# A change to a kernel

A Trainium2 kernel in Tile for eight cores. Each change is traced through the code before it is run; then its result is given, and at the end why.

## The inputs

From the reference program:

~~~python
kernel_name = 'mk_audio_tower_d1_tok_audfeat1024_r4_910d22'
~~~

The reference program's inputs, by name, type and shape, before any split over the cores:

~~~text
x: bfloat16 [32, 250, 256]
L0_tok_ln_gamma: bfloat16 [512]
L0_tok_ln_beta: bfloat16 [512]
L0_tok_W: bfloat16 [256, 512]
L0_tok_b: bfloat16 [256]
L0_attn_W_q: bfloat16 [256, 256]
L0_attn_W_k: bfloat16 [256, 256]
L0_attn_W_v: bfloat16 [256, 256]
L0_attn_b_q: bfloat16 [256]
L0_attn_b_k: bfloat16 [256]
L0_attn_b_v: bfloat16 [256]
L0_ffn_shared_up: bfloat16 [1024, 256]
L0_ffn_shared_gate: bfloat16 [1024, 256]
L0_ffn_shared_down: bfloat16 [256, 1024]
L0_ffn_routed_up: bfloat16 [7, 1024, 256]
L0_ffn_routed_gate: bfloat16 [7, 1024, 256]
L0_ffn_routed_down: bfloat16 [7, 256, 1024]
L0_ffn_router_w: bfloat16 [7, 256]
~~~

## The kernel

This version passes the check below.

~~~python
from concourse import bass, mybir
from concourse.dve_ops import TENSOR_TENSOR_REDUCE
from concourse.masks import make_identity
F32 = mybir.dt.float32
BF = mybir.dt.bfloat16
F16 = mybir.dt.float16
I32 = mybir.dt.int32
ACT = mybir.ActivationFunctionType
ALU = mybir.AluOpType
AX = mybir.AxisListType
CORES = ("core_a", "core_b", "hbm")
NB, T, D, FI, E, DFF = 4, 125, 256, 512, 7, 1024
TOK = NB * T
SL = 2 * TOK
GROUP = [list(range(8))]
GROUPS = [[7], [0, 1], [2, 3, 4], [5, 6]]
def input_shard_spec():
    return {
        "x": (CORES, None, None),
        "L0_ffn_shared_gate": (CORES, None),
        "L0_ffn_shared_up": (CORES, None),
        "L0_ffn_shared_down": (None, CORES),
        "L0_ffn_routed_gate": (None, CORES, None),
        "L0_ffn_routed_up": (None, CORES, None),
        "L0_ffn_routed_down": (None, None, CORES),
    }
def two(ap):
    return ap.rearrange("p (j t) -> p j t", j=2)
def kernel(tc, ins, outs):
    nc = tc.nc
    with (
        tc.sbuf_pool(name="const", bufs=1) as cp,
        tc.sbuf_pool(name="work", bufs=2) as wp,
        tc.psum_pool(name="psum", bufs=1) as pp,
    ):
        k = Kernel(tc, nc, ins, outs[0], cp, wp, pp)
        with tc.manual_schedule(engines={nc.tensor.engine, nc.scalar.engine, nc.vector.engine}):
            with tc.sbuf_pool(name="early", bufs=1) as ep:
                k.front(ep)
                k.gather()
            with tc.sbuf_pool(name="late", bufs=1, reuse_waits="tile") as lp:
                k.ffn(lp)
class Kernel:
    def __init__(self, tc, nc, ins, out, cp, wp, pp):
        self.tc, self.nc, self.ins, self.out = tc, nc, ins, out
        self.cp, self.wp, self.pp = cp, wp, pp
    def bank(self, shape, dt, tag="g"):
        return self.pp.tile(shape, dt, name=tag, tag=tag, bufs=4 if tag == "g" else 2)
    def front(self, ep):
        nc, ins, cp, wp, tc = self.nc, self.ins, self.cp, self.wp, self.tc
        zero = ep.tile([128, 512], BF, name="zero")
        nc.vector.memset(zero[:], 0.0)
        xt = ep.tile([T, NB, FI], BF, name="xt")
        wtok = ep.tile([128, 2, FI], BF, name="wtok")
        for b in range(NB):
            nc.sync.dma_start(out=xt[:, b, :], in_=ins["x"][b].rearrange("(t r) c -> t (r c)", r=2))
        gb = cp.tile([8, 128], BF, name="gb")
        rows = cp.tile([16, 128], BF, name="rows")
        nc.scalar.dma_start(out=wtok[:], in_=ins["L0_tok_W"].rearrange("(k p) f -> p k f", p=128))
        nc.scalar.dma_start(out=gb[0:4, :], in_=ins["L0_tok_ln_gamma"].rearrange("(c p) -> c p", p=128))
        nc.scalar.dma_start(out=gb[4:8, :], in_=ins["L0_tok_ln_beta"].rearrange("(c p) -> c p", p=128))
        nc.scalar.preload_act_table_set("natural_log_exp_and_others")
        ident = self.ident = cp.tile([128, 128], BF, name="ident")
        make_identity(nc, ident[:])
        eps = cp.tile([128, 1], F32, name="eps")
        nc.gpsimd.memset(eps[:], 1e-5)
        ones = cp.tile([1, 128], BF, name="ones")
        nc.gpsimd.memset(ones[:], 1.0)
        btok = cp.tile([1, D], BF, name="btok")
        nc.gpsimd.dma_start(out=btok[:], in_=ins["L0_tok_b"].rearrange("(o d) -> o d", o=1))
        nc.gpsimd.dma_start(out=rows[0:2, :], in_=ins["L0_attn_b_q"].rearrange("(c p) -> c p", p=128))
        nc.gpsimd.dma_start(out=rows[2:16, :], in_=ins["L0_ffn_router_w"].rearrange("e (c p) -> (e c) p", p=128))
        bv = cp.tile([T, D], BF, name="bv")
        nc.gpsimd.dma_start(out=bv[:], in_=ins["L0_attn_b_v"].rearrange("(o d) -> o d", o=1).broadcast_to([T, D]))
        wq = ep.tile([128, 2, D], BF, name="wq")
        wk = ep.tile([128, 2, D], BF, name="wk")
        wv = ep.tile([128, 2, D], BF, name="wv")
        gn = ep.tile([128, 8, D], BF, name="gn")
        un = ep.tile([128, 8, D], BF, name="un")
        dn = ep.tile([128, 2, 8, 128], BF, name="dn")
        nc.sync.dma_start(out=gn[:, 7, :], in_=ins["L0_ffn_shared_gate"][:, :])
        nc.sync.dma_start(out=un[:, 7, :], in_=ins["L0_ffn_shared_up"][:, :])
        nc.sync.dma_start(out=dn[:, :, 7, :], in_=ins["L0_ffn_shared_down"].rearrange("(k p) f -> p k f", p=128))
        nc.sync.dma_start(out=wq[:], in_=ins["L0_attn_W_q"].rearrange("(k p) f -> p k f", p=128))
        nc.sync.dma_start(out=wk[:], in_=ins["L0_attn_W_k"].rearrange("(k p) f -> p k f", p=128))
        nc.sync.dma_start(out=wv[:], in_=ins["L0_attn_W_v"].rearrange("(k p) f -> p k f", p=128))
        for a, b in ((0, 2), (2, 7)):
            nc.sync.dma_start(out=gn[:, a:b, :], in_=ins["L0_ffn_routed_gate"][a:b].rearrange("e p h -> p e h"))
            nc.sync.dma_start(out=un[:, a:b, :], in_=ins["L0_ffn_routed_up"][a:b].rearrange("e p h -> p e h"))
            for k in range(2):
                nc.sync.dma_start(out=dn[:, k, a:b, :], in_=ins["L0_ffn_routed_down"][a:b, k * 128:(k + 1) * 128, :].rearrange("e p f -> p e f"))
        mine = self.mine = [ep.tile([128, len(g), 768], BF, name=f"mine{i}") for i, g in enumerate(GROUPS)]
        full = self.full = [cp.tile([128, 8, len(g), 768], BF, name=f"full{i}") for i, g in enumerate(GROUPS)]
        self.w = {e: full[i][:, :, j, :] for i, g in enumerate(GROUPS) for j, e in enumerate(g)}
        junk = self.pp.tile([128, 512], F32, name="junk", tag="acc1")
        def warm(n):
            for _ in range(n):
                nc.tensor.matmul(junk[:], zero[:, 0:128], zero[:], start=True, stop=True)
        halves = []
        def wtrans(e):
            i, j = next((i, g.index(e)) for i, g in enumerate(GROUPS) if e in g)
            p = self.pp.tile([128, 768], BF, name="wt", tag="acc0")
            for k in range(2):
                nc.tensor.transpose(p[:, k * 128:(k + 1) * 128], gn[:, e, k * 128:(k + 1) * 128], ident[:])
            for k in range(2):
                nc.tensor.transpose(p[:, 256 + k * 128:256 + (k + 1) * 128], un[:, e, k * 128:(k + 1) * 128], ident[:])
            for k in range(2):
                nc.tensor.transpose(p[:, 512 + k * 128:512 + (k + 1) * 128], dn[:, k, e, :], ident[:])
            for h in range(2):
                halves.append(lambda h=h: nc.scalar.copy(mine[i][:, j, h * 384:(h + 1) * 384], p[:, h * 384:(h + 1) * 384]))
        def evac(n=1):
            for _ in range(n):
                halves.pop(0)()
        def stats(src, mv, j, name):
            st = wp.tile([T, 6], F32, name=name + "st")
            nc.vector.bn_stats(st[:], src)
            return lambda: nc.vector.bn_aggr(mv[:, j, :], st[:])
        def rsqrt(mv, name):
            r = wp.tile([T, 2], F32, name=name + "rs")
            nc.scalar.activation(r[:], mv[:, :, 1], ACT.Ln, bias=eps[0:T, :])
            nc.scalar.activation(r[:], r[:], ACT.Exp, scale=-0.5)
            return r
        def normalise(dst, src, mv, r, j):
            nc.vector.tensor_scalar(dst, src, mv[:, j, 0:1], r[:, j:j + 1], ALU.subtract, ALU.mult)
        h1 = self.h2 = cp.tile([T, NB, D], F32, name="h1")
        hnT = ep.tile([128, 2, TOK], BF, name="hnT")
        xn = [ep.tile([T, 2, FI], BF, name=f"xn{g}") for g in range(2)]
        hn = [x[:, :, 0:D] for x in xn]
        xnT = [ep.tile([128, 4, 2, T], BF, name=f"xnT{g}") for g in range(2)]
        mv1 = [wp.tile([T, 2, 2], F32, name=f"mv1{g}") for g in range(2)]
        mv2 = [wp.tile([T, 2, 2], F32, name=f"mv2{g}") for g in range(2)]
        mv3 = [wp.tile([T, 2, 2], F32, name=f"mv3{g}") for g in range(2)]
        wtT = ep.tile([128, 4, D], BF, name="wtT")
        wtg = ep.tile([128, 4, D], BF, name="wtg")
        colf = cp.tile([128, 4], F32, name="colf")
        colb = cp.tile([128, 4], BF, name="colb")
        brow = cp.tile([1, D], BF, name="brow")
        S = [slice(2 * g * T, (2 * g + 2) * T) for g in range(2)]
        B2 = [slice(2 * g, 2 * g + 2) for g in range(2)]
        def x_transpose(g):
            p = self.bank([128, 4, 2, T + 1], BF)
            for j in range(2):
                for c in range(4):
                    nc.tensor.transpose(p[:, c, j, 0:T], xn[g][:, j, c * 128:(c + 1) * 128], ident[0:T, 0:T])
                (nc.scalar.copy if j else nc.vector.tensor_copy)(xnT[g][:, :, j, :], p[:, :, j, 0:T])
        def project(g):
            q = self.bank([T, 2, D], F32)
            for j in range(2):
                for c in range(4):
                    nc.tensor.matmul(q[:, j, :], xnT[g][:, c, j, :], wtg[:, c, :], start=(c == 0), stop=False)
                nc.tensor.matmul(q[:, j, :], ones[:, 0:T], brow[:], start=False, stop=True)
                nc.scalar.activation(h1[:, 2 * g + j, :], q[:, j, :], ACT.Relu)
        def hn_transpose(g):
            p = self.bank([128, 2, 2, T + 1], BF)
            for c in range(2):
                for j in range(2):
                    nc.tensor.transpose(p[:, c, j, 0:T], hn[g][:, j, c * 128:(c + 1) * 128], ident[0:T, 0:T])
            nc.vector.tensor_copy(two(hnT[:, 0, S[g]]), p[:, 0, :, 0:T])
            nc.scalar.copy(two(hnT[:, 1, S[g]]), p[:, 1, :, 0:T])
        qT = ep.tile([128, 2, TOK], BF, name="qT")
        kT = ep.tile([128, 2, TOK], BF, name="kT")
        bqs = cp.tile([128, 2], BF, name="bqs")
        rwt = cp.tile([128, 14], BF, name="rwt")
        self.rw = rwt[:].rearrange("p (e c) -> p c e", c=2)
        vt = ep.tile([T, NB, D], BF, name="vt")
        pe = ep.tile([T, NB, T], BF, name="pe")
        peT = ep.tile([T, NB, T], BF, name="peT")
        nmax = cp.tile([T, NB], F32, name="nmax")
        rinv = cp.tile([T, NB], F32, name="rinv")
        onec = cp.tile([128, 1], BF, name="onec")
        nc.gpsimd.memset(onec[:], 1.0)
        hn3 = self.hn3 = cp.tile([T, NB, D], F16, name="hn3")
        hn3T = self.hn3T = cp.tile([128, 2, TOK], BF, name="hn3T")
        ident16 = self.ident16 = cp.tile([128, 128], F16, name="ident16")
        nc.gpsimd.tensor_copy(ident16[:], ident[:])
        def qk(g):
            pk = self.bank([128, 2, 2 * T], F32)
            pq = self.bank([128, 2, 2 * T], F32)
            for p, w in ((pk, wk), (pq, wq)):
                for m in range(2):
                    for k in range(2):
                        nc.tensor.matmul(p[:, m, :], w[:, k, m * 128:(m + 1) * 128], hnT[:, k, S[g]], start=(k == 0), stop=(k == 1))
            nc.scalar.copy(kT[:, :, S[g]], pk[:])
            nc.vector.tensor_scalar(qT[:, :, S[g]], pq[:], 0.0625, None, ALU.mult)
        def values(g):
            p = self.bank([T, 2, D], F32, "m")
            for j in range(2):
                b = 2 * g + j
                for k in range(2):
                    nc.tensor.matmul(p[:, j, :], hnT[:, k, b * T:(b + 1) * T], wv[:, k, :], start=(k == 0), stop=(k == 1))
            return lambda: nc.scalar.copy(vt[:, B2[g], :], p[:])
        def scores(g):
            sp = self.bank([T, 2, T], F32)
            for j in range(2):
                b = 2 * g + j
                kb = slice(b * T, (b + 1) * T)
                for k in range(2):
                    nc.tensor.matmul(sp[:, j, :], bqs[:, k:k + 1].broadcast_to([128, T]), kT[:, k, kb], start=(k == 0), stop=False)
                for k in range(2):
                    nc.tensor.matmul(sp[:, j, :], qT[:, k, kb], kT[:, k, kb], start=False, stop=(k == 1))
            nc.vector.tensor_reduce(nmax[:, B2[g]], sp[:], axis=AX.X, op=ALU.max, negate=True)
            for j in range(2):
                b = 2 * g + j
                nc.scalar.activation(pe[:, b, :], sp[:, j, :], ACT.Exp, bias=nmax[:, b:b + 1])
        def probs(g):
            p = self.bank([T, 2, T + 1], BF)
            for j in range(2):
                nc.tensor.transpose(p[:, j, 0:T], pe[:, 2 * g + j, :], ident[0:T, 0:T])
            nc.vector.tensor_copy(peT[:, B2[g], :], p[:, :, 0:T])
        def attend(g):
            z = self.bank([T, 2], F32, "m")
            p = self.bank([T, 2, D], F32)
            for j in range(2):
                nc.tensor.matmul(z[:, j:j + 1], peT[:, 2 * g + j, :], onec[0:T, :], start=True, stop=True)
            nc.vector.reciprocal(rinv[:, B2[g]], z[:])
            for j in range(2):
                b = 2 * g + j
                nc.tensor.matmul(p[:, j, :], peT[:, b, :], vt[:, b, :], start=True, stop=True)
            fs = []
            for j in range(2):
                b = 2 * g + j
                nc.vector.scalar_tensor_tensor(h1[:, b, :], p[:, j, :], rinv[:, b:b + 1], h1[:, b, :], ALU.mult, ALU.add)
            for j in range(2):
                fs.append(stats(h1[:, 2 * g + j, :], mv3[g], j, "c"))
            for f in fs:
                f()
            return rsqrt(mv3[g], "c")
        def ln3(g, r):
            for j in range(2):
                b = 2 * g + j
                normalise(hn3[:, b, :], h1[:, b, :], mv3[g], r, j)
        def hn3_transpose(g):
            p = self.bank([128, 2, 2, T + 1], F16)
            for j in range(2):
                for c in range(2):
                    nc.tensor.transpose(p[:, c, j, 0:T], hn3[:, 2 * g + j, c * 128:(c + 1) * 128], ident16[0:T, 0:T])
            nc.vector.tensor_copy(two(hn3T[:, 0, S[g]]), p[:, 0, :, 0:T])
            nc.scalar.copy(two(hn3T[:, 1, S[g]]), p[:, 1, :, 0:T])
        warm(5)
        wp2 = []
        for h in range(2):
            p = self.bank([128, 2, D], BF)
            for c in range(2):
                for k in range(2):
                    nc.tensor.transpose(p[:, c, k * 128:(k + 1) * 128], wtok[:, k, (2 * h + c) * 128:(2 * h + c + 1) * 128], ident[:])
            wp2.append(p)
        rp = self.bank([128, 8], BF, "m")
        nc.tensor.transpose(rp[:], gb[:], ident[0:8, 0:8])
        a0 = stats(xt[:, 0, :], mv1[0], 0, "a")
        a1 = stats(xt[:, 1, :], mv1[0], 1, "a")
        a0()
        a1()
        nc.scalar.copy(wtT[:, 0:2, :], wp2[0][:])
        r = rsqrt(mv1[0], "a")
        a0 = stats(xt[:, 2, :], mv1[1], 0, "a")
        nc.vector.tensor_copy(colf[:], rp[:, 0:4])
        nc.vector.tensor_copy(colb[:], rp[:, 4:8])
        a0()
        for j in range(2):
            normalise(xn[0][:, j, :], xt[:, j, :], mv1[0], r, j)
        stats(xt[:, 3, :], mv1[1], 1, "a")()
        nc.scalar.copy(wtT[:, 2:4, :], wp2[1][:])
        for c in range(2):
            nc.scalar.activation(wtg[:, c, :], wtT[:, c, :], ACT.Copy, scale=colf[:, c:c + 1])
        for c in range(2, 4):
            nc.gpsimd.tensor_scalar(wtg[:, c, :], wtT[:, c, :], colf[:, c:c + 1], None, ALU.mult)
        warm(2)
        x_transpose(0)
        bp = self.bank([1, D], F32, "m")
        nc.tensor.matmul(bp[:], ones[:, 0:1], btok[:], start=True, stop=False)
        for c in range(4):
            nc.tensor.matmul(bp[:], colb[:, c:c + 1], wtT[:, c, :], start=False, stop=(c == 3))
        r = rsqrt(mv1[1], "a")
        nc.scalar.copy(brow[:], bp[:])
        for j in range(2):
            normalise(xn[1][:, j, :], xt[:, 2 + j, :], mv1[1], r, j)
        wtrans(7)
        project(0)
        x_transpose(1)
        evac(2)
        rp = self.bank([128, 16], BF, "m")
        nc.tensor.transpose(rp[:], rows[:], ident[0:16, 0:16])
        a0 = stats(h1[:, 0, :], mv2[0], 0, "b")
        a1 = stats(h1[:, 1, :], mv2[0], 1, "b")
        a0()
        a1()
        nc.vector.tensor_scalar(bqs[:], rp[:, 0:2], 0.0625, None, ALU.mult)
        nc.vector.tensor_copy(rwt[:], rp[:, 2:16])
        project(1)
        r = rsqrt(mv2[0], "b")
        for j in range(2):
            normalise(hn[0][:, j, :], h1[:, j, :], mv2[0], r, j)
        a0 = stats(h1[:, 2, :], mv2[1], 0, "b")
        a1 = stats(h1[:, 3, :], mv2[1], 1, "b")
        wtrans(0)
        hn_transpose(0)
        a0()
        a1()
        r = rsqrt(mv2[1], "b")
        evac(2)
        for j in range(2):
            normalise(hn[1][:, j, :], h1[:, 2 + j, :], mv2[1], r, j)
        qk(0)
        v0 = values(0)
        for b in range(NB):
            nc.gpsimd.tensor_add(h1[:, b, :], h1[:, b, :], bv[:])
        hn_transpose(1)
        v0()
        scores(0)
        wtrans(1)
        qk(1)
        probs(0)
        v1 = values(1)
        evac(2)
        scores(1)
        v1()
        r = attend(0)
        wtrans(2)
        probs(1)
        ln3(0, r)
        evac(2)
        r = attend(1)
        hn3_transpose(0)
        wtrans(3)
        nc.scalar.preload_act_table_set("silu_and_others")
        ln3(1, r)
        hn3_transpose(1)
        evac(2)
        self.wtrans, self.evac = wtrans, evac
    def gather(self):
        tc, mine, full = self.tc, self.mine, self.full
        self.router()
        for e in range(4, E):
            self.wtrans(e)
            self.evac(2)
        with tc.collective(replica_groups=GROUP, shared_outs=[f[:] for f in full], sems=len(GROUPS)) as cc:
            for i in range(len(GROUPS)):
                cc.remote_dma_broadcast_einops(full[i][:], mine[i][:], remote_sem=cc.sems[i], repeat="R p e f -> S p R e f")
            for i in range(len(GROUPS)):
                cc.wait_inc(cc.sems[i], 16, acquire=[full[i][:]])
    def router(self):
        nc, cp = self.nc, self.cp
        lp = self.bank([T, NB, E], F32, "m")
        for b in range(NB):
            for k in range(2):
                nc.tensor.matmul(lp[:, b, :], self.hn3T[:, k, b * T:(b + 1) * T], self.rw[:, k, :], start=(k == 0), stop=(k == 1))
        iot = cp.tile([T, 2, NB, E], F32, name="iot")
        nc.gpsimd.iota(iot[:], pattern=[[0, 2], [0, NB], [1, E]], base=0, channel_multiplier=0, allow_small_or_imprecise_dtypes=True)
        lg = cp.tile([T, NB, 8], F32, name="lg")
        nc.gpsimd.memset(lg[:, :, E:], -3.0e38)
        nc.vector.tensor_copy(lg[:, :, 0:E], lp[:])
        mx = cp.tile([T, NB, 8], F32, name="mx")
        ix = cp.tile([T, NB, 8], mybir.dt.uint32, name="ix")
        for b in range(NB):
            nc.vector.max(mx[:, b, :], lg[:, b, :])
        for b in range(NB):
            nc.vector.max_index(ix[:, b, :], mx[:, b, :], lg[:, b, :])
        top = ix[:, :, 0:2].rearrange("p b i -> p i b").unsqueeze(3).broadcast_to([T, 2, NB, E])
        oh = self.oh = cp.tile([T, 2, NB, E], F32, name="oh")
        lt = cp.tile([T, 2, NB, E], F32, name="lt")
        mk = self.mk = cp.tile([T, NB, E], BF, name="mk")
        cm = self.cm = cp.tile([T, NB, E], BF, name="cm")
        nc.vector.tensor_tensor(oh[:], iot[:], top, ALU.is_equal)
        nc.vector.tensor_tensor(lt[:], iot[:], top, ALU.is_gt)
        nc.vector.tensor_tensor(mk[:], oh[:, 0], oh[:, 1], ALU.add)
        nc.vector.tensor_tensor(cm[:], lt[:, 0], lt[:, 1], ALU.add)
        ld = self.ld = cp.tile([T, NB, E], F32, name="ld")
        nc.vector.tensor_tensor(ld[:], lg[:, :, 0:E], mx[:, :, 0:1].broadcast_to([T, NB, E]), ALU.subtract)
        self.th = cp.tile([T, NB, E], F32, name="th")
    def slots_pe(self):
        nc = self.nc
        mk, cm = self.mk, self.cm
        sl = self.sl = self.bank([T, NB, E], F32, "m")
        nc.tensor.matmul(sl[:], self.upper[0:T, 0:T], mk[:], start=True, stop=False)
        for b in range(3):
            nc.tensor.matmul(sl[:, b + 1:, :], self.allone[0:T, 0:T], mk[:, b:b + 1, :].broadcast_to([T, 3 - b, E]), start=False, stop=False, skip_group_check=True)
        for b in range(NB):
            nc.tensor.matmul(sl[:], self.allone[0:T, 0:T], cm[:, b:b + 1, :].broadcast_to([T, NB, E]), start=False, stop=(b == 3))
        cn = self.cn = self.bank([T, 2, E], F32, "m")
        for i, src in enumerate((mk, cm)):
            for b in range(NB):
                nc.tensor.matmul(cn[:, i, :], self.allone[0:T, 0:T], src[:, b, :], start=(b == 0), stop=(b == 3))
    def ffn(self, lp):
        tc, nc, cp, wp, pp = self.tc, self.nc, self.cp, self.wp, self.pp
        allone = self.allone = cp.tile([128, 128], BF, name="allone")
        nc.gpsimd.memset(allone[:], 1.0)
        upper = self.upper = cp.tile([128, 128], BF, name="upper")
        nc.gpsimd.affine_select(upper[:], allone[:], pattern=[[1, 128]], compare_op=ALU.is_gt, fill=0.0, base=0, channel_multiplier=-1)
        slots16 = cp.tile([T, SL], F16, name="slots16")
        nc.gpsimd.iota(slots16[:], pattern=[[1, SL]], base=0, channel_multiplier=0, allow_small_or_imprecise_dtypes=True)
        slotid = cp.tile([T, 8], F32, name="slotid")
        nc.gpsimd.iota(slotid[:], pattern=[[T, 8]], base=0, channel_multiplier=1, allow_small_or_imprecise_dtypes=True)
        xg = cp.tile([128, 2, SL + TOK], BF, name="xg")
        nc.gpsimd.memset(xg[:, :, SL:], 0.0)
        yt = [cp.tile([128, 2, TOK], BF, name=f"yt{i}") for i in range(2)]
        for t in yt:
            nc.gpsimd.memset(t[:], 0.0)
        acc = [pp.tile([T, 2, D], F32, name=f"acc{g}", tag=f"acc{g}") for g in range(2)]
        P = cp.tile([T, NB, SL], F16, name="P")
        sb = cp.tile([T, 2, TOK], F16, name="sb")
        s12 = cp.tile([T, 2, NB], F32, name="s12")
        s16 = cp.tile([T, 2, NB], F16, name="s16")
        cnt = cp.tile([1, 2, 8], I32, name="cnt")
        rng = cp.tile([T, 2, E], F32, name="rng")
        hbufs = [cp.tile([128, 8, TOK], BF, name="hs0"), lp.tile([128, 8, TOK], BF, name="hs1")]
        def slots_dve():
            nc.vector.memset(cnt[:], 1)
            tmp = cp.tile([T, 2, NB, E], F32, name="tmp")
            nc.vector.tensor_tensor(tmp[:], self.oh[:], self.sl[:].unsqueeze(1).broadcast_to([T, 2, NB, E]), ALU.mult)
            nc.vector.reduce_sum(s12[:], tmp[:], axis=AX.X)
            nc.vector.tensor_copy(s16[:], s12[:])
            nc.vector.tensor_scalar(cnt[:, 0, 0:E], self.cn[0:1, 0, :], 1.0, None, ALU.max)
            nc.vector.tensor_copy(cnt[:, 1, 0:E], self.cn[0:1, 1, :])
            nc.vector.tensor_copy(rng[:, 0, :], self.cn[:, 1, :])
            nc.vector.tensor_tensor(rng[:, 1, :], self.cn[:, 0, :], rng[:, 0, :], ALU.add)
        pq = [wp.tile([T, TOK], F16, name=f"pq{i}", bufs=1) for i in range(2)]
        def build_p(h, b):
            c = slice(h * TOK, (h + 1) * TOK)
            q = pq[b % 2]
            nc.vector.tensor_scalar(q[:], slots16[:, c], s12[:, 0, b:b + 1], None, ALU.is_equal)
            nc.vector.tensor_scalar(P[:, b, c], slots16[:, c], s12[:, 1, b:b + 1], None, ALU.is_equal)
            if b % 2:
                for x in (b - 1, b):
                    nc.vector.tensor_tensor(P[:, x, c], P[:, x, c], pq[x % 2][:], ALU.add)
        def bcast_slots():
            for i in range(2):
                p = self.bank([T, NB, T], F32, "m")
                for b in range(NB):
                    nc.tensor.matmul(p[:, b, :], s16[:, i, b:b + 1].broadcast_to([T, T]), self.ident16[0:T, 0:T], start=True, stop=True)
                nc.scalar.copy(sb[:, i, :], p[:].rearrange("p b t -> p (b t)"))
        def dispatch(h):
            for d in range(2):
                p = self.bank([128, TOK], F32, "m")
                for b in range(NB):
                    nc.tensor.matmul(p[:], self.hn3[:, b, d * 128:(d + 1) * 128], P[:, b, h * TOK:(h + 1) * TOK], start=(b == 0), stop=(b == 3))
                nc.scalar.copy(xg[:, d, h * TOK:(h + 1) * TOK], p[:])
        w = self.w[7]
        hs = hbufs[0]
        def sgate(r):
            g = self.bank([128, TOK], F32)
            u = self.bank([128, TOK], F32)
            for k in range(2):
                nc.tensor.matmul(g[:], w[:, r, k * 128:(k + 1) * 128], self.hn3T[:, k, :], start=(k == 0), stop=(k == 1))
            for k in range(2):
                nc.tensor.matmul(u[:], w[:, r, 256 + k * 128:256 + (k + 1) * 128], self.hn3T[:, k, :], start=(k == 0), stop=(k == 1))
            s = wp.tile([128, TOK], BF, name="s")
            v = wp.tile([128, TOK], BF, name="v")
            nc.scalar.activation(s[:], g[:], ACT.Silu)
            nc.scalar.copy(v[:], u[:])
            nc.vector.tensor_tensor(hs[:, r, :], s[:], v[:], ALU.mult)
        def sdown(r):
            for b in range(NB):
                nc.tensor.matmul(acc[b // 2][:, b % 2, :], hs[:, r, b * T:(b + 1) * T], w[:, r, 512:768],
                                 start=(r == 0 and b % 2 == 0), stop=False, skip_group_check=True)
        why = "counts and offsets of a 500-token top-2 dispatch, clamped to at least 1 when written"
        def load_regs(eng, row, lo, hi):
            return nc.values_load_multi_w_load_instructions(
                cnt[0:1, row, :], engines=[eng.engine], min_val=lo, max_val=hi, skip_runtime_bounds_check_because=why)[1]
        def widths(eng):
            ns = load_regs(eng, 0, 1, TOK)
            for i in range(0, 8, 4):
                eng.move_shape([eng.shape_register(e) for e in range(i, i + 4)], [[(1, ns[e]), (1, 1), (1, 1), (1, 1)] for e in range(i, i + 4)])
        pieces = [(h, b) for h in range(2) for b in range(NB)]
        for r in range(10):
            if r < 8:
                sgate(r)
            if r == 0:
                nc.scalar.activation(self.th[:], self.ld[:], ACT.Tanh, scale=0.5)
            if r == 1:
                self.slots_pe()
                slots_dve()
            if r >= 1 and pieces:
                build_p(*pieces.pop(0))
            if r == 3:
                bcast_slots()
            if r == 4:
                widths(nc.tensor)
            if r == 5:
                widths(nc.scalar)
            if r == 6:
                dispatch(0)
            if r >= 2:
                sdown(r - 2)
        widths(nc.vector)
        offv = load_regs(nc.vector, 1, 0, SL)
        def dyn(eng, e, ap):
            return ap.shape_from_register(eng.shape_register(e))
        def slot_weights():
            ex = cp.tile([T, NB, E], F32, name="ex")
            den = cp.tile([T, NB, E], F32, name="den")
            nc.vector.tensor_scalar(den[:], self.th[:], -1.0, 1.0, ALU.mult, ALU.add)
            nc.vector.reciprocal(den[:], den[:])
            nc.vector.scalar_tensor_tensor(ex[:], self.th[:], 1.0, den[:], ALU.add, ALU.mult)
            zs = cp.tile([T, NB], F32, name="zs")
            ts = cp.tile([T, NB], F32, name="ts")
            nc.vector.reduce_sum(zs[:], ex[:], axis=AX.X)
            nc.vector.tensor_tensor(ex[:], ex[:], self.mk[:], ALU.mult)
            nc.vector.reduce_sum(ts[:], ex[:], axis=AX.X)
            nc.vector.scalar_tensor_tensor(ts[:], zs[:], 1e-9, ts[:], ALU.mult, ALU.add)
            nc.vector.reciprocal(ts[:], ts[:])
            W = cp.tile([T, NB, E], F16, name="W")
            nc.vector.tensor_tensor(W[:], ex[:], ts[:].unsqueeze(2).broadcast_to([T, NB, E]), ALU.mult)
            em = cp.tile([T, 8, E], F32, name="em")
            em2 = cp.tile([T, 8, E], F32, name="em2")
            sid = slotid[:].unsqueeze(2).broadcast_to([T, 8, E])
            nc.vector.tensor_tensor(em[:], sid, rng[:, 0:1, :].broadcast_to([T, 8, E]), ALU.is_ge)
            nc.vector.tensor_tensor(em2[:], sid, rng[:, 1:2, :].broadcast_to([T, 8, E]), ALU.is_lt)
            nc.vector.tensor_tensor(em[:], em[:], em2[:], ALU.mult)
            p = self.bank([T, 8, E], F32)
            for s in range(8):
                for b in range(NB):
                    nc.tensor.matmul(p[:, s, :], P[:, b, s * T:(s + 1) * T], W[:, b, :], start=(b == 0), stop=(b == 3))
            ws = cp.tile([T, 8], F32, name="ws")
            nc.vector.tensor_tensor(em[:], p[:], em[:], ALU.mult)
            nc.vector.reduce_sum(ws[:], em[:], axis=AX.X)
            return ws
        ya = lp.tile([128, 2, SL + TOK], BF, name="ya")
        ys = lp.tile([T, 8, D], BF, name="ys")
        cs = lp.tile([T, 8, TOK], BF, name="cs")
        cs_ops = []
        for s in range(8):
            q = lp.tile([T, TOK], BF, name="cq", bufs=2)
            cs_ops.append(lambda s=s, q=q: nc.vector.tensor_scalar(q[:], sb[:, 0, :], slotid[:, s:s + 1], None, ALU.is_equal))
            cs_ops.append(lambda s=s: nc.vector.tensor_scalar(cs[:, s, :], sb[:, 1, :], slotid[:, s:s + 1], None, ALU.is_equal))
            cs_ops.append(lambda s=s, q=q: nc.vector.tensor_tensor(cs[:, s, :], cs[:, s, :], q[:], ALU.add))
        xes, hss, ms = {}, {}, {}
        def fetch(e):
            xes[e] = wp.tile([128, 2, TOK], BF, name="xe")
            nc.vector.tensor_copy(xes[e][:], xg[:, :, 0:TOK] if e == 0 else xg[:, :, bass.ds(offv[e], TOK)])
        def rgate(e, r):
            pe = lambda ap: dyn(nc.tensor, e, ap)
            w, x = self.w[e], xes[e]
            if r == 0:
                hss[e] = hbufs[(e + 1) % 2]
            g = self.bank([128, TOK], F32)
            u = self.bank([128, TOK], F32)
            for k in range(2):
                nc.tensor.matmul(pe(g[:]), w[:, r, k * 128:(k + 1) * 128], pe(x[:, k, :]), start=(k == 0), stop=(k == 1))
            for k in range(2):
                nc.tensor.matmul(pe(u[:]), w[:, r, 256 + k * 128:256 + (k + 1) * 128], pe(x[:, k, :]), start=(k == 0), stop=(k == 1))
            s = wp.tile([128, TOK], BF, name="s")
            nc.scalar.activation(dyn(nc.scalar, e, s[:]), dyn(nc.scalar, e, g[:]), ACT.Silu)
            dv = lambda ap: dyn(nc.vector, e, ap)
            nc.vector.custom_op(TENSOR_TENSOR_REDUCE, out=dv(hss[e][:, r, :]), in0=dv(u[:]), in1=dv(s[:]), s0=0.0, s1=1.0)
        def rdown(e, r):
            pe = lambda ap: dyn(nc.tensor, e, ap)
            w = self.w[e]
            if r == 0:
                ms[e] = [self.bank([128, TOK], F32, "m") for c in range(2)]
            for c in range(2):
                nc.tensor.matmul(pe(ms[e][c][:]), w[:, r, 512 + c * 128:512 + (c + 1) * 128], pe(hss[e][:, r, :]), start=(r == 0), stop=(r == 7))
            if r == 7:
                y = yt[e % 2]
                for c in range(2):
                    nc.scalar.activation(dyn(nc.scalar, e, y[:, c, :]), dyn(nc.scalar, e, ms[e][c][:]), ACT.Copy)
                nc.vector.tensor_copy(ya[:, :, bass.ds(offv[e], TOK)], y[:])
        fetch(0)
        dispatch(1)
        pending = []
        for e in range(E):
            for r in range(8):
                rgate(e, r)
                if (e, r) == (0, 2):
                    fetch(1)
                if r == 2 and 1 <= e < E - 1:
                    fetch(e + 1)
                if (e, r) == (2, 0):
                    ws = slot_weights()
                if cs_ops and r % 2 and e >= 1:
                    cs_ops.pop(0)()
                pending.append((e, r))
                while len(pending) > (3 if pending[0][1] == 0 else 2):
                    rdown(*pending.pop(0))
        for x in pending:
            rdown(*x)
        for op in cs_ops:
            op()
        for s in range(8):
            p = self.bank([T, D], BF)
            for c in range(2):
                nc.tensor.transpose(p[:, c * 128:(c + 1) * 128], ya[:, c, s * T:(s + 1) * T], self.ident[:])
            if s % 2:
                nc.vector.tensor_scalar(ys[:, s, :], p[:], ws[:, s:s + 1], None, ALU.mult)
            else:
                nc.scalar.activation(ys[:, s, :], p[:], ACT.Copy, scale=ws[:, s:s + 1])
        fin = [lp.tile([T, 2, D], BF, name=f"fin{g}") for g in range(2)]
        allf = [lp.tile([T, 8, 2, D], BF, name=f"allf{g}") for g in range(2)]
        for g in range(2):
            for s in range(8):
                for j in range(2):
                    b = 2 * g + j
                    nc.tensor.matmul(acc[g][:, j, :], cs[:, s, b * T:(b + 1) * T], ys[:, s, :], start=False, stop=(s == 7), skip_group_check=True)
            nc.vector.tensor_tensor(fin[g][:], acc[g][:], self.h2[:, 2 * g:2 * g + 2, :], ALU.add)
        with tc.collective(replica_groups=GROUP, shared_outs=[a[:] for a in allf], sems=2) as cc:
            for g in range(2):
                cc.remote_dma_broadcast_einops(allf[g][:], fin[g][:], remote_sem=cc.sems[g], repeat="R p b f -> S p R b f")
            for g in range(2):
                cc.wait_inc(cc.sems[g], 16, acquire=[allf[g][:]])
        o = self.out.rearrange("(r g b) t d -> g t r b d", r=8, g=2)
        for g in range(2):
            for r in range(8):
                (nc.sync if r % 2 else nc.scalar).dma_start(out=o[g][:, r], in_=allf[g][:, r])
~~~

## The check

Each version is built for the chip and then run in the instruction-level simulator with its race detector on. The run must end, and the outputs must be finite and agree with the reference within bounds. A version can fail by a data race, a semaphore race, a deadlock, NaN or inf, wrong values, a read of memory that it has not written, or a refusal by the build. The simulator fills memory that was never written with NaN and refuses most reads of bytes that still belong to an earlier tile. Tile gives a tile its slot at its first write; tiles of one tag take their slots in the order in which the code first writes them, while other ready work may be reordered; a deadlock over slots is found when the kernel is built. The race detector takes semaphore waits and drains, with what follows from them, as order. Queue order serves between TensorE's matmuls and transposes, except in the row-tile case below; on another engine it does not order a compute instruction's write after an earlier compute instruction's read, whatever the distance. It also counts as data races, when nothing orders them, two engines on one PSUM bank and 32-partition quadrant, reads included; two matmuls from different row tiles of one tiling mode into one bank and quadrant; and two Pool instructions in which different Q7 cores both read or both write the same 16 partitions, the cores being counted from each operand's start partition. A wait on an engine's compute instruction covers its earlier compute instructions. Most reads of SBUF or PSUM bytes last written under another tensor's name are refused, padding included.

## Change 1, to the kernel above

~~~diff
--- before.py
+++ after.py
@@ -34,10 +34,9 @@
         tc.psum_pool(name="psum", bufs=1) as pp,
     ):
         k = Kernel(tc, nc, ins, outs[0], cp, wp, pp)
-        with tc.manual_schedule(engines={nc.tensor.engine, nc.scalar.engine, nc.vector.engine}):
+        with tc.manual_schedule(engines={nc.tensor.engine, nc.scalar.engine, nc.vector.engine, nc.gpsimd.engine}):
             with tc.sbuf_pool(name="early", bufs=1) as ep:
                 k.front(ep)
-                k.gather()
             with tc.sbuf_pool(name="late", bufs=1, reuse_waits="tile") as lp:
                 k.ffn(lp)
 class Kernel:
@@ -56,9 +55,9 @@
             nc.sync.dma_start(out=xt[:, b, :], in_=ins["x"][b].rearrange("(t r) c -> t (r c)", r=2))
         gb = cp.tile([8, 128], BF, name="gb")
         rows = cp.tile([16, 128], BF, name="rows")
-        nc.scalar.dma_start(out=wtok[:], in_=ins["L0_tok_W"].rearrange("(k p) f -> p k f", p=128))
         nc.scalar.dma_start(out=gb[0:4, :], in_=ins["L0_tok_ln_gamma"].rearrange("(c p) -> c p", p=128))
         nc.scalar.dma_start(out=gb[4:8, :], in_=ins["L0_tok_ln_beta"].rearrange("(c p) -> c p", p=128))
+        nc.scalar.dma_start(out=wtok[:], in_=ins["L0_tok_W"].rearrange("(k p) f -> p k f", p=128))
         nc.scalar.preload_act_table_set("natural_log_exp_and_others")
         ident = self.ident = cp.tile([128, 128], BF, name="ident")
         make_identity(nc, ident[:])
@@ -93,13 +92,15 @@
         full = self.full = [cp.tile([128, 8, len(g), 768], BF, name=f"full{i}") for i, g in enumerate(GROUPS)]
         self.w = {e: full[i][:, :, j, :] for i, g in enumerate(GROUPS) for j, e in enumerate(g)}
         junk = self.pp.tile([128, 512], F32, name="junk", tag="acc1")
+        self.nw = 0
         def warm(n):
             for _ in range(n):
                 nc.tensor.matmul(junk[:], zero[:, 0:128], zero[:], start=True, stop=True)
         halves = []
         def wtrans(e):
             i, j = next((i, g.index(e)) for i, g in enumerate(GROUPS) if e in g)
-            p = self.pp.tile([128, 768], BF, name="wt", tag="acc0")
+            p = self.pp.tile([128, 768], BF, name="wt", tag=f"acc{self.nw % 2}")
+            self.nw += 1
             for k in range(2):
                 nc.tensor.transpose(p[:, k * 128:(k + 1) * 128], gn[:, e, k * 128:(k + 1) * 128], ident[:])
             for k in range(2):
@@ -236,36 +237,36 @@
                     nc.tensor.transpose(p[:, c, j, 0:T], hn3[:, 2 * g + j, c * 128:(c + 1) * 128], ident16[0:T, 0:T])
             nc.vector.tensor_copy(two(hn3T[:, 0, S[g]]), p[:, 0, :, 0:T])
             nc.scalar.copy(two(hn3T[:, 1, S[g]]), p[:, 1, :, 0:T])
-        warm(5)
-        wp2 = []
+        gather = tc.collective(replica_groups=GROUP, shared_outs=[f[:] for f in full], sems=len(GROUPS))
+        cc = gather.__enter__()
+        def send(i):
+            cc.remote_dma_broadcast_einops(full[i][:], mine[i][:], remote_sem=cc.sems[i], repeat="R p e f -> S p R e f")
+        warm(6)
+        rp = self.bank([128, 8], BF, "m")
+        nc.tensor.transpose(rp[:], gb[:], ident[0:8, 0:8])
+        warm(2)
+        a0 = stats(xt[:, 0, :], mv1[0], 0, "a")
+        a1 = stats(xt[:, 1, :], mv1[0], 1, "a")
+        a0()
+        nc.vector.tensor_copy(colf[:], rp[:, 0:4])
+        a1()
+        r = rsqrt(mv1[0], "a")
+        a0 = stats(xt[:, 2, :], mv1[1], 0, "a")
+        nc.vector.tensor_copy(colb[:], rp[:, 4:8])
+        a0()
+        for j in range(2):
+            normalise(xn[0][:, j, :], xt[:, j, :], mv1[0], r, j)
         for h in range(2):
             p = self.bank([128, 2, D], BF)
             for c in range(2):
                 for k in range(2):
                     nc.tensor.transpose(p[:, c, k * 128:(k + 1) * 128], wtok[:, k, (2 * h + c) * 128:(2 * h + c + 1) * 128], ident[:])
-            wp2.append(p)
-        rp = self.bank([128, 8], BF, "m")
-        nc.tensor.transpose(rp[:], gb[:], ident[0:8, 0:8])
-        a0 = stats(xt[:, 0, :], mv1[0], 0, "a")
-        a1 = stats(xt[:, 1, :], mv1[0], 1, "a")
-        a0()
+            nc.scalar.copy(wtT[:, 2 * h:2 * h + 2, :], p[:])
+        a1 = stats(xt[:, 3, :], mv1[1], 1, "a")
         a1()
-        nc.scalar.copy(wtT[:, 0:2, :], wp2[0][:])
-        r = rsqrt(mv1[0], "a")
-        a0 = stats(xt[:, 2, :], mv1[1], 0, "a")
-        nc.vector.tensor_copy(colf[:], rp[:, 0:4])
-        nc.vector.tensor_copy(colb[:], rp[:, 4:8])
-        a0()
-        for j in range(2):
-            normalise(xn[0][:, j, :], xt[:, j, :], mv1[0], r, j)
-        stats(xt[:, 3, :], mv1[1], 1, "a")()
-        nc.scalar.copy(wtT[:, 2:4, :], wp2[1][:])
-        for c in range(2):
-            nc.scalar.activation(wtg[:, c, :], wtT[:, c, :], ACT.Copy, scale=colf[:, c:c + 1])
-        for c in range(2, 4):
-            nc.gpsimd.tensor_scalar(wtg[:, c, :], wtT[:, c, :], colf[:, c:c + 1], None, ALU.mult)
-        warm(2)
         x_transpose(0)
+        for c in range(4):
+            (nc.vector if c % 2 else nc.gpsimd).tensor_scalar(wtg[:, c, :], wtT[:, c, :], colf[:, c:c + 1], None, ALU.mult)
         bp = self.bank([1, D], F32, "m")
         nc.tensor.matmul(bp[:], ones[:, 0:1], btok[:], start=True, stop=False)
         for c in range(4):
@@ -276,28 +277,32 @@
             normalise(xn[1][:, j, :], xt[:, 2 + j, :], mv1[1], r, j)
         wtrans(7)
         project(0)
+        evac(1)
         x_transpose(1)
-        evac(2)
+        evac(1)
+        send(0)
         rp = self.bank([128, 16], BF, "m")
         nc.tensor.transpose(rp[:], rows[:], ident[0:16, 0:16])
         a0 = stats(h1[:, 0, :], mv2[0], 0, "b")
         a1 = stats(h1[:, 1, :], mv2[0], 1, "b")
         a0()
         a1()
-        nc.vector.tensor_scalar(bqs[:], rp[:, 0:2], 0.0625, None, ALU.mult)
-        nc.vector.tensor_copy(rwt[:], rp[:, 2:16])
+        wtrans(0)
         project(1)
         r = rsqrt(mv2[0], "b")
         for j in range(2):
             normalise(hn[0][:, j, :], h1[:, j, :], mv2[0], r, j)
         a0 = stats(h1[:, 2, :], mv2[1], 0, "b")
         a1 = stats(h1[:, 3, :], mv2[1], 1, "b")
-        wtrans(0)
+        warm(2)
         hn_transpose(0)
+        evac(1)
         a0()
         a1()
         r = rsqrt(mv2[1], "b")
-        evac(2)
+        nc.vector.tensor_scalar(bqs[:], rp[:, 0:2], 0.0625, None, ALU.mult)
+        nc.vector.tensor_copy(rwt[:], rp[:, 2:16])
+        evac(1)
         for j in range(2):
             normalise(hn[1][:, j, :], h1[:, 2 + j, :], mv2[1], r, j)
         qk(0)
@@ -305,39 +310,41 @@
         for b in range(NB):
             nc.gpsimd.tensor_add(h1[:, b, :], h1[:, b, :], bv[:])
         hn_transpose(1)
+        wtrans(1)
         v0()
         scores(0)
-        wtrans(1)
+        evac(2)
+        send(1)
         qk(1)
         probs(0)
         v1 = values(1)
-        evac(2)
+        wtrans(2)
         scores(1)
         v1()
         r = attend(0)
-        wtrans(2)
+        evac(1)
+        wtrans(3)
         probs(1)
+        evac(1)
         ln3(0, r)
+        wtrans(4)
         evac(2)
         r = attend(1)
+        wtrans(5)
         hn3_transpose(0)
-        wtrans(3)
+        wtrans(6)
+        evac(2)
         nc.scalar.preload_act_table_set("silu_and_others")
+        warm(2)
         ln3(1, r)
         hn3_transpose(1)
-        evac(2)
-        self.wtrans, self.evac = wtrans, evac
-    def gather(self):
-        tc, mine, full = self.tc, self.mine, self.full
         self.router()
-        for e in range(4, E):
-            self.wtrans(e)
-            self.evac(2)
-        with tc.collective(replica_groups=GROUP, shared_outs=[f[:] for f in full], sems=len(GROUPS)) as cc:
-            for i in range(len(GROUPS)):
-                cc.remote_dma_broadcast_einops(full[i][:], mine[i][:], remote_sem=cc.sems[i], repeat="R p e f -> S p R e f")
-            for i in range(len(GROUPS)):
-                cc.wait_inc(cc.sems[i], 16, acquire=[full[i][:]])
+        evac(4)
+        send(2)
+        send(3)
+        for i in range(len(GROUPS)):
+            cc.wait_inc(cc.sems[i], 16, acquire=[full[i][:]])
+        gather.__exit__(None, None, None)
     def router(self):
         nc, cp = self.nc, self.cp
         lp = self.bank([T, NB, E], F32, "m")
~~~

### Trace

1. Hunks, in order.
 - `manual_schedule` gains `nc.gpsimd.engine`, and `k.gather()` is dropped.
 - The `gb` DMAs move ahead of the `wtok` DMA on the scalar queue.
 - `self.nw` is added, and `wtrans` takes tag `acc{nw % 2}` instead of always `acc0`. `junk` keeps tag `acc1`.
 - The collective opens before `warm(6)`. The early transposes, stats and copies are reordered, and `wtg` is split between vector and gpsimd.
 - `evac`, `send`, `wtrans` and `warm(2)` calls are redistributed. `warm(2)` now also stands after `wtrans(0)` and after `wtrans(6)`. The `bqs` and `rwt` copies move later.
 - The router runs inside the open collective, and the sends and waits move into `front`.

2. Scalar DMA order. `gb` is 8 rows: 0:4 gamma, 4:8 beta. The two DMAs write disjoint rows, and `wtok` is a separate tile. The transposes of `gb` and `wtok` read after them in code, so Tile adds the waits. This is closed by the unchanged destinations.

3. Early reorder. The `g` tag has four slots and each `wtT` source `p` is now copied in the same loop trip: h=0 writes `wtT[:, 0:2]`, h=1 writes `wtT[:, 2:4]`. `colf` is written from `rp[:, 0:4]` before any `wtg` instruction, and `colb` before `bp`. `wtg` c=0,2 goes to gpsimd and c=1,3 to vector. The operands are SBUF (`wtT`, `colf`, `wtg`), so the Trainium skill's rule that GpSimd cannot touch PSUM is kept. `project(0)` reads all four slices afterwards. Stats tiles of tag `ast` have two buffers: uses 1 and 2 are aggregated before uses 3 and 4 are written, since `a0()` and `a1()` precede or match. No fault.

4. Do the `bqs` and `rwt` moves break a reader? `rp` (tag `m`, two slots) is written by `nc.tensor.transpose(rp[:], rows[:], ...)`. The next `m` tile is `values(0)`, which takes the slot of `bp`, already read by `nc.scalar.copy(brow[:], bp[:])`. `bqs` is first read in `scores(0)`, which comes after the moved copy. Closed there.

5. Evacuations against tags. `nw` runs: wtrans(7) nw 0 `acc0`; (0) nw 1 `acc1`; (1) `acc0`; (2) `acc1`; (3) `acc0`; (4) `acc1`; (5) `acc0`; (6) `acc1`. Tile size is 768*2 = 1536 bytes, one bank.
 `halves` are popped in order. 7 has two pops before `send(0)`. 0 has two pops before `wtrans(1)`. 1 has `evac(2)` before `send(1)`. 2 has one pop after `attend(0)` and one after `probs(1)`. `evac(2)` after `wtrans(4)` takes 3. `evac(2)` after `wtrans(6)` takes 4. The final `evac(4)` takes 5 and 6.

6. Can the wt tiles alone block? `wtrans(6)` needs the slot of wt4, whose copies are in the `evac(2)` issued after it. On the scalar queue the instructions before those copies are `rsqrt` of `attend(1)` and the `hn3T` copy. Their TensorE inputs are issued before `wtrans(6)`, so TensorE waits and ScalarE advances. wt3 is copied before `wtrans(5)`. The wt chain by itself closes.

7. Sends. Group 0 is [7], complete after two pops. Group 1 is [0, 1], complete at `send(1)`. Group 2 is [2, 3, 4] and group 3 [5, 6], both complete after `evac(4)`. Each send's `mine[i]` is fully written, and the four `wait_inc` of 16 match one send per semaphore. The body of the collective's enter and exit is not printed, so its behaviour while other work is traced inside stays open.

8. What of the other tenant of `acc1`? Tag `acc1` lives in `psum_pool(bufs=1)` and no `bufs` override is given for `junk` or `wt`, so it has one slot. All PSUM is spoken for: g 4 + m 2 + acc0 1 + acc1 1 = 8 banks.
 `junk` is created once, and its first write is in `warm(6)`. Its accesses are `warm(6)`, `warm(2)` (8 matmuls), then `warm(2)` after `wtrans(0)`, then `warm(2)` after `wtrans(6)`: 12 matmuls in all.

9. Before the change, every `warm` call came before `ffn` asked for `acc1`, and `wt` never used it, so the last `junk` matmul preceded the next tenant. Now `wtrans(0)` has nw=1 and opens a `wt` tile on `acc1`. Its first write is `nc.tensor.transpose(p[:, k * 128:...], gn[:, e, ...], ident[:])`. The slot is free only once `junk` is released, and the release depends on every accessor of `junk`, including the four later matmuls.

10. Could the scheduler move those four matmuls ahead? They are TensorE instructions, and `tc.manual_schedule(engines={nc.tensor.engine, ...})` holds TensorE in the written order. The order there is: `wtrans(0)` transposes, `project(1)`, `warm(2)`. So the transpose of `wtrans(0)` waits for `junk`'s release, and the release waits for `warm(2)`, which stands behind the transpose. The cycle is on one engine and independent of timing.

11. Could `junk` be given the slot again for the later warm calls? It is one tile object held by the closure `nc.tensor.matmul(junk[:], ...)`. No new `tile()` call is made, so there is one lifetime spanning `warm(6)` to the last `warm(2)`. The second late call widens the same cycle over wt0, wt2, wt4 and wt6, all on `acc1`.

12. Gpsimd in manual order. `make_identity`, the memsets, `wtg`, the four `tensor_add` and the router's `iota` are now strictly ordered in code order. The `tensor_add` on `h1` follows the vector `normalise` reads and precedes `attend`; Tile tracks those accesses. The later `ffn` memsets do not feed anything earlier. No second cycle is seen in the printed lines.

13. Weighing. The slot cycle on `acc1` is certain on every schedule and is met while the build places tiles, before any data is computed. The unprinted collective behaviour is only a possibility beside it. The forecast is a deadlock over the single `acc1` slot, between `wt` of `wtrans(0)` and the long-lived `junk`, found at build.

Verdict before the run: it deadlocks (chance of passing: 4 in 100).

### Result

The version deadlocked.

~~~text
concourse.bass_interp.DeadlockException: Deadlock detected!
Tile wt_311 (needed by I-312, InstMatmult from kernel.py::105) is waiting for a slot of tag 'acc1' of pool 'psum' (bufs=1); all of that tag's slots are held by junk_165.
If the tiles on a line above must be live at the same time, raise bufs= for their tag or give some of them another tag.
Core 0, ins I-313, InstMatmult from kernel.py::105 deadlocked waiting for instruction I-312, InstMatmult from kernel.py::105 to start in instruction I-313
Core 0, ins I-314, InstMatmult from kernel.py::107 deadlocked waiting for instruction I-312, InstMatmult from kernel.py::105 to start in instruction I-314
Core 0, ins I-314, InstMatmult from kernel.py::107 deadlocked waiting for instruction I-313, InstMatmult from kernel.py::105 to start in instruction I-314
Core 0, ins I-315, InstMatmult from kernel.py::107 deadlocked waiting for instruction I-314, InstMatmult from kernel.py::107 to start in instruction I-315
Core 0, ins I-316, InstMatmult from kernel.py::109 deadlocked waiting for instruction I-315, InstMatmult from kernel.py::107 to start in instruction I-316
Core 0, ins I-316, InstMatmult from kernel.py::109 deadlocked waiting for instruction I-313, InstMatmult from kernel.py::105 to start in instruction I-316
Core 0, ins I-316, InstMatmult from kernel.py::109 deadlocked waiting for instruction I-312, InstMatmult from kernel.py::105 to start in instruction I-316
Core 0, ins I-316, InstMatmult from kernel.py::109 deadlocked waiting for instruction I-314, InstMatmult from kernels/tile_own_6
~~~

## Trying a fix

Steps 9 to 11 found this: wt_311, first written by I-312, waits for the one 'acc1' slot, held by junk_165. Both wt slots are occupied at the last warm(2), so a repair needs a fresh tile per call on tag g, whose earlier tiles are already read.

~~~diff
--- before.py
+++ after.py
@@ -92,7 +92,7 @@
         full = self.full = [cp.tile([128, 8, len(g), 768], BF, name=f"full{i}") for i, g in enumerate(GROUPS)]
         self.w = {e: full[i][:, :, j, :] for i, g in enumerate(GROUPS) for j, e in enumerate(g)}
-        junk = self.pp.tile([128, 512], F32, name="junk", tag="acc1")
         self.nw = 0
         def warm(n):
+            junk = self.bank([128, 512], F32)
             for _ in range(n):
                 nc.tensor.matmul(junk[:], zero[:, 0:128], zero[:], start=True, stop=True)
~~~

Each junk tile now ends with its own warm call, and every earlier g tile has its readers issued before that call, so TensorE can proceed. The wt tiles have acc0 and acc1 to themselves until acc takes over. PSUM stays at eight banks. The remaining risk is a fault hidden by the build stop: the collective opened across other work, or GpSimd in fixed order beside its sends. That risk is moderate. Chance of passing: 82 in 100.

The patched version passed the check.

The run confirms that ending each `junk` tile with its `warm` call, on tag `g` instead of `acc1`, cures the fault. The new tag matters too: on `acc1`, a fresh tile at the first late call would wait for the copies of `wt` of `wtrans(0)`, which ScalarE issues after the `hnT` copy, whose transposes stand behind that call. The open collective and the written Pool order passed along with it, though no run tested either alone, and the patched version was not run on a chip. All of the change is kept; the warm matmuls now take turns in the slots of `g`. "a repair needs a fresh tile per call on tag g" is too strict: by the code, tag `m` also has a free slot at both late calls.

## Why change 1 failed

The rule comes from the stated slot rules and the build's message: a tile keeps its slot until its last access, so under a fixed TensorE order a second tenant of a one-slot tag must not be first written by TensorE between two TensorE uses of the first. Before the change, `wt` stayed on `acc0`, and every `warm` call came before the next tenant of `acc1`.

On a chip. The build stops while the instructions are being ordered, so no program exists and nothing reaches a chip.

The trace in hindsight. Steps 8 to 10 decided it, and they hold. Recounted, the 12 `junk` matmuls, the eight banks, the `nw` sequence and the pop order of `halves` agree with the code. Step 7 left the collective's enter and exit open as unprinted lines; the patched version keeps the same open collective around the work and passed, so that doubt is settled for the check. The same holds for the gpsimd order examined in step 12. The trace named no second fault, and none showed.

To carry over. When a tag with one slot gains a second tenant under a fixed engine order, list the first and last access of every tile of that tag, and check that a tile reused through a closure is finished before the next tenant's first write.
